# A change to a kernel

A Trainium2 kernel in Tile. Each change is traced through the code before it is run; then its result is given, and at the end why.

## The inputs

From the reference program:

~~~python
kernel_name = 'mk_gnn_preln_d1_gnn_r8_bad59f'
def setup_inputs(seed: int=0):
    np.random.seed(seed)
    _w = jnp.asarray
    def _rec_inputs():
        import jax
        import jax.numpy as jnp
        _gk = jax.random.key(seed)
        x = -0.0003713 + 1 * jax.random.normal(jax.random.fold_in(_gk, 1), (12500, 256), jnp.float32)
        src = jax.random.randint(jax.random.fold_in(_gk, 2), (200000,), 0, 12500, jnp.int32)
        dst = jnp.minimum((12500 * jax.random.uniform(jax.random.fold_in(_gk, 3), (200000,)) ** 2.0).astype(jnp.int32), 99999)
        _o = jnp.argsort(dst, stable=True)
        src = src[_o]
        dst = dst[_o]
        return (x, src, dst)
    x, src, dst = _rec_inputs()
    def _L0_gnn_setup():
        import jax, jax.numpy as jnp
        import numpy as np
        N, HID, HEADS = (6250, 256, 8)
        D = HID // HEADS
        E = 100000
        def _gnn_layer(x, edge_index, Wq, bq, Wk, bk, Wv, bv, Wskip, bskip, gamma, beta):
            n = x.shape[0]
            src, dst = (edge_index[0], edge_index[1])
            q = (x @ Wq + bq).reshape(n, HEADS, D)
            k = (x @ Wk + bk).reshape(n, HEADS, D)
            v = (x @ Wv + bv).reshape(n, HEADS, D)
            logits = jnp.einsum('ehd,ehd->eh', q[dst], k[src]) / jnp.sqrt(jnp.float32(D))
            seg_max = jax.ops.segment_max(logits, dst, num_segments=n)
            expv = jnp.exp(logits - seg_max[dst])
            denom = jax.ops.segment_sum(expv, dst, num_segments=n)
            attn = expv / denom[dst]
            agg = jax.ops.segment_sum(attn[:, :, None] * v[src], dst, num_segments=n)
            out = agg.reshape(n, HID) + (x @ Wskip + bskip)
            h = jax.nn.gelu(out, approximate=False)
            y = x + h
            mu = jnp.mean(y, axis=-1, keepdims=True)
            var = jnp.var(y, axis=-1, keepdims=True)
            return (y - mu) / jnp.sqrt(var + 1e-05) * gamma + beta
        key = jax.random.key(seed)
        ks = jax.random.split(key, 12)
        s = 0.02
        x = jax.random.normal(ks[0], (N, HID), dtype=jnp.float32)
        edge_index = jax.random.randint(ks[1], (2, E), 0, N, dtype=jnp.int64)
        Wq = jax.random.normal(ks[2], (HID, HID), dtype=jnp.float32) * s
        bq = jnp.zeros((HID,), dtype=jnp.float32)
        Wk = jax.random.normal(ks[3], (HID, HID), dtype=jnp.float32) * s
        bk = jnp.zeros((HID,), dtype=jnp.float32)
        Wv = jax.random.normal(ks[4], (HID, HID), dtype=jnp.float32) * s
        bv = jnp.zeros((HID,), dtype=jnp.float32)
        Wskip = jax.random.normal(ks[5], (HID, HID), dtype=jnp.float32) * s
        bskip = jnp.zeros((HID,), dtype=jnp.float32)
        gamma = jnp.ones((HID,), dtype=jnp.float32)
        beta = jnp.zeros((HID,), dtype=jnp.float32)
        return {'x': x, 'edge_index': edge_index, 'Wq': Wq, 'bq': bq, 'Wk': Wk, 'bk': bk, 'Wv': Wv, 'bv': bv, 'Wskip': Wskip, 'bskip': bskip, 'gamma': gamma, 'beta': beta}
    _L0_gnn_all = _L0_gnn_setup()
    _L0_gnn_in = {k: v for k, v in _L0_gnn_all.items() if k in ('Wq', 'bq', 'Wk', 'bk', 'Wv', 'bv', 'Wskip', 'bskip', 'gamma', 'beta')}
    del _L0_gnn_all
    return {'x': x, 'src': src, 'dst': dst, 'L0_gnn_Wq': _L0_gnn_in['Wq'], 'L0_gnn_bq': _L0_gnn_in['bq'], 'L0_gnn_Wk': _L0_gnn_in['Wk'], 'L0_gnn_bk': _L0_gnn_in['bk'], 'L0_gnn_Wv': _L0_gnn_in['Wv'], 'L0_gnn_bv': _L0_gnn_in['bv'], 'L0_gnn_Wskip': _L0_gnn_in['Wskip'], 'L0_gnn_bskip': _L0_gnn_in['bskip'], 'L0_gnn_gamma': _L0_gnn_in['gamma'], 'L0_gnn_beta': _L0_gnn_in['beta']}
~~~

## The kernel

This version passes the check below. Parts that the changes do not touch are left out, as marked.

~~~python
import bisect
import math
from contextlib import ExitStack
import concourse.bass as bass
import concourse.tile as tile
from concourse import mybir
from concourse._compat import with_exitstack
# ... lines 8 to 13 stand in the diff
AF = mybir.ActivationFunctionType
OP = mybir.AluOpType
# ... lines 16 to 21 left out
PSUM = bass.MemoryType.PSUM
DRAM = bass.MemoryType.DRAM
P = 128
HEADS = 8
BIG = 1.0e38
OFF = 1 << 20
EPS = 1e-5
S = 8
K = 3
CH = K * P
WN = 64
NARROW = {0: 0, 2: 32, 1: 64, 3: 96}
WNN = 32
USED = {WNN: 30, WN: 60}
FIN_FIRST, WALKED = 15, 47
HALF = P // 2
SURE = 51
DENSE = 16
SKIP = 6128
FIRST = 72
RUNS = (16, 7, 6, 5, 5, 4, 4, 4, 4, 3, 3, 3, 3, 3, 3, 3)
ROUNDS = ((0, 4), (4, 8), (8, 12), (12, 16))
# ... lines 44 to 49 stand in the diff
NOWHERE = 96.0
IN_RANGE = "every node's number in the tables made on the chip is clamped to the list of nodes"
@with_exitstack
def gnn_kernel(ctx: ExitStack, tc: tile.TileContext, x, src, dst, Wq, bq, Wk, bk, Wv, bv,
               Wskip, bskip, gamma, beta, out):
    nc = tc.nc
    N, HID = x.shape
    E = src.shape[0]
# ... lines 58 to 60 left out
    KV = 2 * HID
    NBLK = N // P + 1
    NP = NBLK * P
    NB = next(n for n in (7, 6, 5, 4, 3, 2, 1) if NBLK % n == 0)
    assert HID % P == 0 and NP + P <= OFF and NBLK <= P and N > P
    dram = ctx.enter_context(tc.tile_pool(name="dram", bufs=1, space=DRAM))
# ... lines 67 to 72 stand in the diff
    w_q = consts.tile([P, KC, HID], F32, name="w_q")
    one_row = consts.tile([3, P], BF16, name="one_row")
    b_q3 = consts.tile([3, HID], BF16, name="b_q3")
# ... lines 76 to 82 stand in the diff
        return nc.sync.dma_start(t, w.rearrange("(c p) n -> p c n", p=P))
    def rows(t, a, queue=nc.scalar):
        return queue.dma_start(t, bass.AP(tensor=a.tensor, offset=a.offset,
                                          ap=[[0, t.shape[0]], [1, HID]]))
    def pieces(b3, b, scale):
        with tc.tile_pool(name="pcs", bufs=1) as pool:
            left = pool.tile([3, 3, HID], F32, name="left")
            t = pool.tile([3, 3, HID], BF16, name="piece")
            own = pool.tile([3, 3], F32, name="piece_of")
            nc.gpsimd.iota(own, pattern=[[-1, 3]], base=0, channel_multiplier=1,
# ... lines 93 to 113 left out
        ps = psum.tile([P, KC, P], F32, name="ps_t")
# ... lines 115 to 118 left out
    def norm_stats(pool, t, mean, rstd):
        n = t.shape[1]
        st = pool.tile([P, n, 6], F32, name="st")
        mv = pool.tile([P, n, 2], F32, name="mv")
# ... lines 123 to 128 left out
    def project(plan, check):
# ... lines 130 to 134 left out
        group = [g for g, n in enumerate(sizes) for _ in range(n)]
        def aside(zero, biases):
            nc.gpsimd.dma_start(h_tab[NP:, :], zero)
            rows(gam, gamma, nc.gpsimd)
# ... lines 139 to 145 stand in the diff
            for _ in range(LATER):
                yield 1
            yield from make_near(tc, near, near_n)
        with tc.tile_pool(name="proj_c", bufs=1) as cpool, \
                tc.tile_pool(name="proj", bufs=2) as pool, \
                tc.tile_pool(name="proj_ps", bufs=2, space=PSUM) as psum:
            def load():
                g = len(x_in)
# ... lines 154 to 156 left out
                xt = pool.tile([P, 4, HID], F32, name="x_in", bufs=5)[:, :n, :]
# ... lines 158 to 167 left out
            def measure(i):
                g = group[i]
                b, n = i - starts[g], sizes[g]
                if b == 0:
                    st = pool.tile([P, 4, 6], F32, name="st", bufs=3)
                    mv = pool.tile([P, 4, 2], F32, name="mv", bufs=4)[:, :n, :]
# ... lines 174 to 183 left out
            def scales(g):
                _, mv, nr, sd = at[g]
                nc.vector.reciprocal(nr[:, :, 1], sd)
                nc.vector.scalar_tensor_tensor(nr[:, :, 0], mv[:, :, 0], -1.0, nr[:, :, 1],
                                               op0=OP.mult, op1=OP.mult)
            def normalise(i):
# ... lines 190 to 194 left out
                nc.scalar.activation(h_of[g][:, b, :], x_in[g][:, b, :], AF.Relu,
                                     scale=nr[:, b, 1:2], bias=nr[:, b, 0:1])
# ... lines 197 to 202 stand in the diff
                ps = psum.tile([P, KC, P], F32, name="ps_t")
                h = h_of[group[i]][:, i - starts[group[i]], :]
                for c in range(KC):
                    nc.tensor.transpose(ps[:, c, :], h[:, c * P:(c + 1) * P], ident)
                hT = pool.tile([P, KC, P], F32, name="hT", bufs=4)
                nc.scalar.copy(hT, ps)
                return hT
            x_in, at, h_of, turned = [], {}, {}, {}
# ... lines 211 to 216 stand in the diff
            for t, w in ((w_kv[:, :, :HID], Wk), (w_kv[:, :, HID:], Wv)):
# ... lines 218 to 224 stand in the diff
                nc.tensor.transpose(warm[:, 0, :], ident, ident)
            measured = summed = counted = scaled = normalised = ahead = 0
            rooted, waiting, full, ends = [], [], [], [a + n for a, n in zip(starts, sizes)]
            filler, rest = aside(zero, biases), 0
            def stats(g):
# ... lines 230 to 258 left out
            for i in range(NBLK):
# ... lines 260 to 294 left out
                nc.vector.tensor_tensor(kvo[:, b, :], ps_kv, b_kv, op=OP.add)
                if b == n - 1:
# ... lines 297 to 303 stand in the diff
                        normal_to(4)
                        turn_to(3)
                    if i == 1:
                        stats(3)
# ... lines 308 to 311 left out
                    if i == 3:
                        stats(4)
# ... lines 314 to 320 left out
                if rest == 0:
                    rest = next(plan, NBLK)
# ... lines 323 to 327 left out
    def queries(q_tab):
        with tc.tile_pool(name="qry", bufs=2) as pool, \
                tc.tile_pool(name="qry_ps", bufs=2, space=PSUM) as psum:
# ... lines 331 to 358 left out
        rstd = pool.tile([P, n], F32, name="rstd2")
# ... lines 360 to 369 left out
    NST = next(n for n in range(K, P)
               if S * ((n - 1) * (CH - 1) + KL * P - 1) >= E - SKIP + ROOM)
# ... lines 372 to 375 left out
    pl = ctx.enter_context(tc.tile_pool(name="plan", bufs=1))
# ... lines 377 to 379 left out
    own = pl.tile([P, KC, HEADS], F32, name="own_heads")
# ... lines 381 to 384 left out
    pen_tab = dram.tile([NST, 2, S, CH + 1], BF16, name="pen_tab")
    run_tab = dram.tile([P, SIDE * sum(RUNS) + P], F32, name="run_tab")
    cnt_tab = dram.tile([P, NBLK, DENSE], I16, name="cnt_tab")
    with tc.tile_pool(name="pln", bufs=1) as pool, tc.tile_pool(name="pln_e", bufs=1) as ep, \
            tc.tile_pool(name="pln_ps", bufs=1, space=PSUM) as psum:
        with tc.manual_schedule():
            project(*make_plan(tc, pool, ep, psum, src, dst, N, HOLDS, NST, NT, dram, ident,
                               flag, idx, d0_row, slot_row, e_tab, pen_tab, run_tab, own))
    fits = nc.values_load(flag[0:1, 0:1], min_val=0, max_val=1)
    many = nc.values_load(flag[0:1, 2:3], min_val=0, max_val=1)
# ... lines 395 to 402 stand in the diff
        queries(q_tab)
        walk_partitions(tc, src, dst, N, NP, HID, ident, flag, q_tab, kv_tab, gtab, dram)
        with tc.tile_pool(name="gfin", bufs=2) as pool, \
                tc.tile_pool(name="gfin_c", bufs=1) as cpool, \
                tc.tile_pool(name="gfin_ps", bufs=2, space=PSUM) as psum:
            b_s = cpool.tile([P, HID], F32, name="b_s")
            bet = cpool.tile([P, HID], F32, name="bet")
            for t, a in ((b_s, bskip), (bet, beta)):
# ... lines 411 to 437 left out
    return bass.AP(tensor=a.tensor, offset=a.offset + first + n - 1, ap=[a.ap[0], [-1, n]])
def fetch_edges(nc, t, a, E, C):
    full, rest = divmod(E, C)
# ... lines 441 to 474 left out
    nc.gpsimd.dma_start(hd_d, bass.AP(tensor=dst.tensor, offset=dst.offset + SKIP + HOLDS - SPARE - 1,
                                      ap=[[HOLDS, S - 1], [1, SPARE + 2]]))
# ... lines 477 to 494 left out
    nc.gpsimd.iota(own, pattern=[[-P // D, own.shape[1]], [1, HEADS]], base=0,
                   channel_multiplier=0, allow_small_or_imprecise_dtypes=True)
# ... lines 497 to 499 left out
    step = pool.tile([NST, 1], F32, name="step")
    nc.gpsimd.iota(step, pattern=[[0, 1]], base=0, channel_multiplier=STEP,
                   allow_small_or_imprecise_dtypes=True)
    slot = pool.tile([NST, CH], F32, name="slot_n")
    nc.gpsimd.iota(slot, pattern=[[1, CH]], base=0, channel_multiplier=0,
                   allow_small_or_imprecise_dtypes=True)
# ... lines 506 to 510 left out
    nc.gpsimd.dma_start(hd, bass.AP(tensor=hd_d.tensor, offset=hd_d.offset,
                                  ap=[[0, NST], [SPARE + 2, S - 1], [1, SPARE + 2]]))
    nc.gpsimd.dma_start(ld, bass.AP(tensor=dst.tensor, offset=dst.offset + E - 1,
                                  ap=[[0, NST], [1, 1]]))
# ... lines 515 to 551 left out
        less = pool.tile([P, DENSE + 1, FIRST], BF16, name="less", tag="dch")
        part = pool.tile([P, DENSE + 1], BF16, name="part")
# ... lines 554 to 582 left out
        ps = psum.tile([P, DENSE + 1], F32, name="ps_w")
# ... lines 584 to 596 left out
        at = pool.tile([NST, S], F32, name="at_f")
# ... lines 598 to 604 left out
        last = pool.tile([NST, S], F32, name="last")
# ... lines 606 to 687 left out
        nc.vector.tensor_tensor(d0, d0, last, op=OP.min)
# ... lines 689 to 694 left out
        nc.vector.tensor_tensor(turn, turn, last, op=OP.min)
# ... lines 696 to 709 left out
        nc.gpsimd.dma_start(d0_row, bass.AP(tensor=d0_d.tensor, offset=d0_d.offset,
                                          ap=[[0, 1], [1, NST * S]]))
# ... lines 712 to 778 left out
        line = pool.tile([1, 3, S], F32, name="line")
# ... lines 780 to 811 left out
        done = ep.tile([1, 2, F], F32, name="done2", tag="chk_d")
        done, more_b = done[:, 0], done[:, 1]
# ... lines 814 to 829 left out
        nc.vector.tensor_scalar(full, done, float(P), None, op0=OP.is_ge)
# ... lines 831 to 842 left out
        one = pool.tile([1, F], F32, name="one", tag="ge_t")
# ... lines 844 to 859 left out
        nc.gpsimd.dma_start(wide, bass.AP(tensor=gvu_d.tensor, offset=gvu_d.offset,
                                        ap=[[0, P], [F, 3], [1, F]]))
# ... lines 862 to 868 left out
        ps = psum.tile([2, P], F32, name="ps_w")
# ... lines 870 to 907 left out
        ps = psum.tile([1, 3, P], F32, name="ps_w")
# ... lines 909 to 926 left out
def make_near(tc, near, near_n):
    nc = tc.nc
    wide = S * WN
    with tc.tile_pool(name="near", bufs=1) as pool:
# ... lines 931 to 944 left out
        for out, cols in ((near, wide), (near_n, near_n.shape[1])):
# ... lines 946 to 985 left out
            if cols < wide:
                ends = pool.tile([6 * S, 1], F32, name="near_e")
                nc.gpsimd.tensor_sub(ends, pick[:, 3:4], pick[:, 5:6])
                for a, w in ((0, WNN), (P, WN)):
                    first = slice(a, a + 4 * w, w)
                    nc.gpsimd.tensor_scalar(out[:, first], grp[:, first], ends, None,
# ... lines 992 to 998 stand in the diff
    SUMS = HID + HEADS
# ... lines 1000 to 1002 left out
    NT = table.shape[1]
    NPAIR = slot_row.shape[1]
    tab = table.rearrange("s n d -> (s n) d")
    NB2 = (h_tab.shape[0] - WN) // (2 * P)
    NR = sum(RUNS)
    latest, stored_out = {}, {}
    def twice(b, n=2):
        return b[:, None, :].to_broadcast([3, n, HID])
# ... lines 1011 to 1013 left out
    def keep(ins):
        before = latest.get(ins.ins.engine)
        if before is not None:
            behind(ins, before)
        latest[ins.ins.engine] = ins.ins.name
        return ins
# ... lines 1020 to 1026 left out
    class Pair:
        own, depth, room = "", 2, None
# ... lines 1029 to 1082 left out
        def skip(self, part=None):
            if not part:
                self.ps = self.ps_o()
                self.keep(nc.tensor.matmul(self.ps, one_row, twice(b_s3), start=True, stop=False,
                                           skip_group_check=True))
# ... lines 1088 to 1095 left out
        def gelu(self):
            self.keep(nc.scalar.activation(self.g, self.ps, AF.Gelu))
        def stats(self):
            self.keep(nc.vector.tensor_add(self.g, self.g, self.h))
            self.measured(self.g)
        def measured(self, g):
            st = self.pool.tile([P, 2, 6], F32, name="st" + self.own)
            self.mv = self.pool.tile([P, 2, 2], F32, name="mv" + self.own, bufs=self.depth)
            for b in range(2):
                self.keep(nc.vector.bn_stats(st[:, b, :], g[:, b, :]))
            for b in range(2):
# ... lines 1107 to 1116 stand in the diff
            for b in range(2):
                self.keep(nc.scalar.activation(self.g[:, b, :], self.g[:, b, :], AF.Identity,
                                               scale=self.rstd[:, b:b + 1],
                                               bias=self.nm[:, b:b + 1]))
        def centred(self):
            for b in range(2):
# ... lines 1123 to 1150 stand in the diff
            if self.nodes is None:
                self.found()
            self.put(self.two(out, self.nodes[b]), self.block(self.y, b), queue)
        def put(self, rows, y, queue):
            before = latest[queue.engine] if self.keep is keep else None
            ins = self.keep(queue.dma_start(rows, y))
            if before in stored_out:
                behind(ins, stored_out[before])
            if before:
                stored_out[ins.ins.name] = stored_out.get(before, before)
            tc.declare_no_dep(ins.ins, group="stores", reason="a node's row is the same in every block")
            tc.add_to_no_dep_group("stores", ins.ins)
    class Half(Pair):
        own, depth = "_l", 4
# ... lines 1165 to 1175 left out
        def spare(self, n):
            return self.room[:, 2 * SUMS + 4 * HID:][:, :n]
# ... lines 1178 to 1197 left out
        def store(self, part, queue=nc.sync):
            self.put(self.rows_of(out, self.nodes[part]), self.parts(self.y)[part], queue)
    rest = []
    with ExitStack() as es:
        def pool_of(name, bufs, **kw):
            return es.enter_context(tc.tile_pool(name=name, bufs=bufs, **kw))
        one = pool_of("wk1", 1)
        gath = pool_of("gath", 6)
        early = pool_of("early", 3)
        hold = pool_of("hold", 2)
        hot = pool_of("hot", 2)
# ... lines 1209 to 1211 left out
        hot_ps = pool_of("hot_ps", 2, space=PSUM)
        xt_ps = pool_of("xt_ps", 1, space=PSUM)
        ag_ps = pool_of("ag_ps", 1, space=PSUM)
        ones = one.tile([P, 1], F32, name="ones")
# ... lines 1216 to 1221 stand in the diff
        low = one.tile([P, P], BF16, name="low")
        less_b = one.tile([P, 1], F32, name="less_b")
        nc.vector.memset(pin, BIG)
        wden = []
        for i in range(2):
            t = one.tile([P, S, HEADS], F32, name=f"wden{i}")
            nc.vector.memset(t, 1.0)
# ... lines 1229 to 1238 stand in the diff
        def where(s):
            return (0, NARROW[s], WNN) if s in NARROW else (s // 2 - 1, s % 2 * WN, WN)
        def prefetch(c):
            g = step[c]
            g["et"] = early.tile([6 * S, CH], BF16, name="et")
            keep(nc.sync.dma_start(g["et"], e_tab[c]))
        def penalties(c):
            g = step[c]
            g["pen"] = early.tile([P, CH + 1], BF16, name="pen", bufs=2)
            keep(nc.sync.dma_start(g["pen"], bass.AP(
# ... lines 1249 to 1261 left out
        def turn_windows(c, part):
            g = step[c]
            tiles = (range(1), range(1, 3))[part]
            ps = hot_ps.tile([P, 2, KC, P], F32, name="ps_hot")[:, :len(tiles)]
            for r, i in enumerate(tiles):
                for k in range(KC):
                    keep(nc.tensor.transpose(ps[:, :, k, r::2] if part else ps[:, 0, k, :],
                                             g["hw"][:, i, k * P:(k + 1) * P], ident))
            turns(latest[PE], (1, 2)[part])
            g["hwT"] = hold.tile([P, 2, KC, P], F32, name="hwT", bufs=1)[:, :len(tiles)]
# ... lines 1272 to 1281 stand in the diff
            for b in range(n):
                for k in range(KC):
# ... lines 1284 to 1290 stand in the diff
                ins = nc.gpsimd.indirect_dma_start(
                    out=t[:, s, :], out_offset=None, in_=kv_tab[:, :],
                    in_offset=bass.IndirectOffsetOnAxis(ap=idx[:, s, j, c:c + 1], axis=0))
# ... lines 1294 to 1298 left out
        waiting = []
# ... lines 1300 to 1306 left out
        def turns(behind, n=1):
            for _ in range(n):
                if waiting:
                    gather_row(*waiting.pop(0), behind)
        def gather_next(c, j):
            if c + 2 < NST and j < tiles_of(c + 2):
                t = gath.tile([P, S, KV], F32, name="kv")
                step[c + 2].setdefault("kv", []).append(t)
# ... lines 1315 to 1321 stand in the diff
            turns(latest[PE], (1, 0, 0, 2)[i])
            keep(nc.scalar.activation(step[c]["to_e"][:, i, :], ps[:, :CH], AF.Relu, scale=-1.0,
                                      bias=ones))
        def hot_n(c, j):
            n = near_n.shape[1]
            if j == 0:
                step[c]["to_n"] = (hot.tile([P, K, n], F32, name="to_n", bufs=1) if c < NST - 1
                                   else done[0].spare(n)[:, None, :])
            ps = hot_ps.tile([P, S * WN], F32, name="ps_hot")[:, :n]
# ... lines 1331 to 1333 left out
            keep(nc.scalar.activation(step[c]["to_n"][:, j, :], ps, AF.Relu, scale=-1.0,
                                      bias=ones))
        def spread(c, j, half):
# ... lines 1337 to 1347 stand in the diff
            g = step[c]
            assert all(row[1:3] != (c, j) for row in waiting)
            k = g["kv"][j][:, 4 * half:4 * half + 4, :HID].rearrange("p (a b) d -> p a b d", a=2)
            keep(nc.vector.tensor_tensor(k, g["qe", half].rearrange("p b a d -> p a b d"), k,
# ... lines 1352 to 1418 left out
        def add_up(c, i, tiles=range(K)):
# ... lines 1420 to 1424 left out
                g["ps", i] = (hot_ps.tile([P, 2 * HID], F32, name="ps_hot")
                              if i == 1 or i == 2 and c > NST - 3 else
                              ag_ps.tile([P, 2 * HID], F32, name="ps_a"))[:, :SUMS]
# ... lines 1428 to 1470 left out
        rest = due[NST]
        extra = [m for m in rest if m >= SURE]
        rest = [m for m in rest if m < SURE]
# ... lines 1474 to 1517 left out
            ps = hot_ps.tile([P, KC, DENSE], F32, name="ps_hot")
# ... lines 1519 to 1524 left out
            ps = hot_ps.tile([P, KC, KC, P], F32, name="ps_hot")
# ... lines 1526 to 1531 left out
            ps = hot_ps.tile([P, KC, DENSE], F32, name="ps_hot")
# ... lines 1533 to 1545 left out
            ps = hot_ps.tile([P, KC + 1, P], F32, name="ps_hot")
# ... lines 1547 to 1579 left out
                ps = hot_ps.tile([P, KC, 2, P], F32, name="ps_hot")
# ... lines 1581 to 1592 left out
                ps = hot_ps.tile([P, 2 * P], F32, name="ps_hot")
# ... lines 1594 to 1607 left out
                self.ps = hot_ps.tile([P, 2, P], F32, name="ps_hot")
# ... lines 1609 to 1617 left out
                self.ps = hot_ps.tile([P, KC, P + 1], F32, name="ps_hot")
# ... lines 1619 to 1624 left out
        def dense_rows(c):
# ... lines 1626 to 1632 left out
            ps = hot_ps.tile([P, KC + 1, P], F32, name="ps_hot")
# ... lines 1634 to 1639 left out
            ps = hot_ps.tile([P, SUMS], F32, name="ps_hot")[:DENSE]
            for h in range(HEADS):
# ... lines 1642 to 1645 left out
                for k in range(KC):
                    keep(nc.tensor.matmul(ps[:, cols], z[:, k * P + h * DENSE:k * P + (h + 1) * DENSE],
                                          wv[:, k, own_cols], start=False, stop=k == KC - 1,
                                          skip_group_check=True))
                keep(nc.tensor.matmul(ps[:, h:h + 1], den[:, at], ones[0:1, :], start=True,
                                      stop=True, skip_group_check=True))
            keep(nc.scalar.copy(row, ps[:, HEADS:]))
            keep(nc.scalar.copy(weight, ps[:, :HEADS]))
            yield
            keep(nc.sync.dma_start(table[0, :DENSE, HEADS:], row))
            keep(nc.sync.dma_start(table[0, :DENSE, :HEADS], weight))
            yield
# ... lines 1658 to 1663 stand in the diff
        prefetch(1)
        windows(1)
# ... lines 1666 to 1669 left out
        tiles = [None] * -(-NR // FOUR)
        counts = counted(tiles)
        def count(upto):
            nonlocal_next = count.next
            while nonlocal_next is not None and nonlocal_next < upto:
                tiles[nonlocal_next] = marks(runs, nonlocal_next)
# ... lines 1676 to 1679 left out
            hot_e(0, i)
        count(4)
# ... lines 1682 to 1687 stand in the diff
            spread(0, 0, half)
        count(12)
# ... lines 1690 to 1695 stand in the diff
        for i in range(S // 2):
            hot_e(1, i)
        gather(1, 0, latest[ACT])
        for j in range(K - 1):
            for half in range(2):
                times(0, j, half)
                spread(0, j + 1, half)
            count(len(tiles) if j else 16)
# ... lines 1704 to 1709 left out
        done, banks = [], {}
        def room(i, parts=2):
            if i % 2 == 0:
                room.tile = gath.tile([P, S, KV], F32, name="kv").rearrange("p s d -> p (s d)")
            half = S * KV // parts
# ... lines 1715 to 1739 left out
        for c in range(NST - 1):
            a = dense(c)
            pair_next = None
            if c in due:
                pair_next = Pair(fin, due[c][0],
                                 lambda: hot_ps.tile([P, 2, KC, P], F32, name="ps_hot"),
# ... lines 1746 to 1750 left out
            if c == NST - 2:
# ... lines 1752 to 1754 left out
                for each in (c, c + 1):
# ... lines 1756 to 1764 stand in the diff
                for half in range(2):
                    times(c, K - 1, half)
                    spread(c + 1, 0, half)
# ... lines 1768 to 1772 left out
                    a.turn()
# ... lines 1774 to 1781 stand in the diff
                    if c == NST - 2:
                        halves_of(HALF, last_nodes, last_rows)
                        done[2].fetch_h()
# ... lines 1785 to 1790 left out
                if before and c < NST - 2:
# ... lines 1792 to 1818 left out
                a.turn()
# ... lines 1820 to 1827 stand in the diff
            if c == ONCE[1]:
# ... lines 1829 to 1832 left out
            if before:
                before.scale()
                before.store(0)
# ... lines 1836 to 1877 left out
            next(ending, None)
# ... lines 1879 to 1885 stand in the diff
                a.add()
# ... lines 1887 to 1896 left out
            if pair:
# ... lines 1898 to 1903 stand in the diff
            turn_windows(c + 2, 1)
            if c + 3 < NST:
# ... lines 1906 to 1921 stand in the diff
            add_up(c, 0, range(K - 1))
            penalties(c + 2)
            hot_e(c + 2, 3)
            before, pair = pair, pair_next
# ... lines 1926 to 1928 left out
        assert all(next(e, None) is None for e in (making, ending)) and count.next is None
        a, c = NST - 2, NST - 1
        assert pair and before and not pair_next and len(done) == 4
        older, early_two, last = pair, done[:2], done[2:]
# ... lines 1933 to 1939 stand in the diff
            p.fetch_sums("whole")
        for p in (before, older):
            p.found(keep)
        older.divisors()
        older.divide(nc.gpsimd)
# ... lines 1945 to 1947 left out
        older.skip()
# ... lines 1949 to 1953 left out
        for p in early_two:
            p.fetch_x(nc.gpsimd)
        hot_n(c, 0)
        older.add()
        early_two[0].turn()
# ... lines 1959 to 1961 left out
        turn_back(c)
# ... lines 1963 to 1976 stand in the diff
        for i in range(3):
# ... lines 1978 to 2009 left out
        last[1].skip()
        last[0].skip()
        for b in range(2):
            before.store(b)
        last[0].fetch_sums()
        last[1].fetch_sums(queue=nc.gpsimd)
        last[1].fetch_x(nc.gpsimd)
        older.centred()
        for p in early_two:
# ... lines 2019 to 2025 stand in the diff
            def held(ins):
                return keep(ins) if ins.ins.engine in (SP, ACT) else ins
            with tc.If(many > 0):
                for n, m in enumerate(extra):
                    p = Pair(fin, m, lambda: hot_ps.tile([P, 2, KC, P], F32, name="ps_hot"),
                             lambda: ag_ps.tile([P, 2 * HID], F32, name="ps_a").rearrange(
                                 "p (b d) -> p b d", b=2), held)
# ... lines 2033 to 2043 stand in the diff
                p.divide()
# ... lines 2045 to 2057 stand in the diff
            p.root()
# ... lines 2059 to 2065 stand in the diff
def walk_partitions(tc, src, dst, N, NP, HID, ident, flag, q_tab, kv_tab, table, dram):
    nc = tc.nc
    E = src.shape[0]
    KV = kv_tab.shape[1]
# ... lines 2070 to 2072 left out
    T = 8
    C = -(-E // (P * T)) * T
    NCHUNK = C // T
    NBLK = NP // P
# ... lines 2077 to 2083 left out
    with tc.tile_pool(name="zero", bufs=1) as pool:
# ... lines 2085 to 2097 left out
    same = edge.tile([P, C], F32, name="same")
    slot = edge.tile([P, C], I32, name="slot")
    label = edge.tile([P, 2], F32, name="label")
    with tc.tile_pool(name="prep", bufs=1) as pool:
# ... lines 2102 to 2107 left out
        own = pool.tile([P, 1], F32, name="own")
        nc.gpsimd.iota(own, pattern=[[0, 1]], base=NP, channel_multiplier=1,
                       allow_small_or_imprecise_dtypes=True)
# ... lines 2111 to 2113 left out
        nc.vector.scalar_tensor_tensor(d, first, own, d, op0=OP.mult, op1=OP.add)
# ... lines 2115 to 2201 left out
        part = (firsts, prev_a[:, T, :])
        labT = pool.tile([P, 2, P], F32, name="labT")
        ps = psum.tile([P, 2, P], F32, name="ps_lab")
# ... lines 2205 to 2233 left out
        step = pool.tile([P, P], F32, name="step")
        nc.gpsimd.iota(step, pattern=[[-1, P]], base=0, channel_multiplier=1,
                       allow_small_or_imprecise_dtypes=True)
# ... lines 2237 to 2239 left out
        before = pool.tile([P, 2, P], F32, name="before")
# ... lines 2241 to 2268 left out
        step = one.tile([P, P], F32, name="s_step")
        nc.gpsimd.iota(step, pattern=[[1, P]], base=0, channel_multiplier=-1,
                       allow_small_or_imprecise_dtypes=True)
        above = one.tile([P, P], F32, name="above")
        below = one.tile([P, P], F32, name="below")
        nc.vector.tensor_scalar(above, step, 0.0, None, op0=OP.is_gt)
        nc.vector.tensor_scalar(below, step, 0.0, None, op0=OP.is_lt)
        ones = one.tile([P, P], F32, name="ones")
        nc.vector.memset(ones, 1.0)
        part = one.tile([P, C], I32, name="part")
# ... lines 2279 to 2304 left out
        nc.tensor.matmul(ps_a, above, base, start=True, stop=True)
# ... lines 2306 to 2330 left out
            at = two.tile([P, 1], I32, name="at")
# ... lines 2332 to 2364 left out
~~~

## The check

Each version is built for the chip and then run in the instruction-level simulator with its race detector on. The run must end, and the outputs must be finite and agree with the reference within bounds. A version can fail by a data race, a semaphore race, a deadlock, NaN or inf, wrong values, a read of memory that it has not written, or a refusal by the build. The simulator fills memory that was never written with NaN and refuses most reads of bytes that still belong to an earlier tile. Tile gives a tile its slot at its first write; tiles of one tag take their slots in the order in which the code first writes them, while other ready work may be reordered; a deadlock over slots is found when the kernel is built.

## Change 1, to the kernel above

~~~diff
--- before.py
+++ after.py
@@ -8,6 +8,7 @@
 from concourse.bass import ds
 from concourse.masks import make_identity
 F32 = mybir.dt.float32
+F32R = mybir.dt.float32r
 BF16 = mybir.dt.bfloat16
 I16 = mybir.dt.int16
 I32 = mybir.dt.int32
@@ -44,6 +45,7 @@
 SIDE, FOUR = 2, 4
 ONCE = (2, 51)
 START, WARM = 4, 18
+QBUFS = 2, 2
 LANDED, GATHERED, ASIDE, LATER = 2, 4, 12, 14
 PAD = 127.0
 ROOM = 128
@@ -67,6 +69,7 @@
     consts = ctx.enter_context(tc.tile_pool(name="consts", bufs=1))
     h_tab = dram.tile([NP + WN, HID], F32, name="h_tab")
     kv_tab = dram.tile([NP, KV], F32, name="kv_tab")
+    xb_tab = dram.tile([NP, HID], F32, name="xb_tab")
     ident = consts.tile([P, P], F32, name="ident")
     make_identity(nc, ident)
     w_s = consts.tile([P, KC, HID], F32, name="w_s")
@@ -76,7 +79,6 @@
     b_s3 = consts.tile([3, HID], BF16, name="b_s3")
     nc.vector.memset(one_row, 1.0)
     gam = consts.tile([P, HID], F32, name="gam")
-    b_o3 = consts.tile([3, HID], BF16, name="b_o3")
     eps = consts.tile([P, 1], F32, name="eps")
     nc.vector.memset(eps, EPS)
     def weights(t, w):
@@ -139,7 +141,7 @@
             for t, w in ((w_q, Wq), (w_s, Wskip)):
                 weights(t, w)
             qscale = 1.0 / math.sqrt(D)
-            for i, (b3, scale) in enumerate(((b_q3, qscale), (b_s3, 1.0), (b_o3, 1.0))):
+            for i, (b3, scale) in enumerate(((b_q3, qscale), (b_s3, 1.0))):
                 yield from pieces(b3, biases[:, i, :], scale)
             nc.vector.tensor_scalar(w_q, w_q, qscale, None, op0=OP.mult)
             yield 1
@@ -197,6 +199,10 @@
                 if b == n - 1:
                     nc.sync.dma_start(h_tab[starts[g] * P:(starts[g] + n) * P, :]
                                       .rearrange("(p b) d -> p b d", p=P), h_of[g])
+                    nc.gpsimd.tensor_add(x_in[g], x_in[g],
+                                         beta_all[:, None, :].to_broadcast([P, n, HID]))
+                    nc.gpsimd.dma_start(xb_tab[starts[g] * P:(starts[g] + n) * P, :]
+                                        .rearrange("(p b) d -> p b d", p=P), x_in[g])
                     for _ in range(1 + (g == 1) * (5 - 3)):
                         load()
             def turn(i):
@@ -211,6 +217,7 @@
             load()
             w_kv = cpool.tile([P, KC, 2 * HID], F32, name="w_kv")
             b_kv = cpool.tile([P, 2 * HID], F32, name="b_kv")
+            beta_all = cpool.tile([P, HID], F32, name="beta_all")
             biases = cpool.tile([3, 3, HID], F32, name="biases")
             zero = cpool.tile([WN, HID], F32, name="zero")
             nc.vector.memset(zero, 0.0)
@@ -218,7 +225,7 @@
                 nc.scalar.dma_start(t, w.rearrange("(c p) n -> p c n", p=P))
             for _ in range(2):
                 load()
-            for t, a in ((b_kv[:, :HID], bk), (b_kv[:, HID:], bv)):
+            for t, a in ((b_kv[:, :HID], bk), (b_kv[:, HID:], bv), (beta_all, beta)):
                 rows(t, a)
             warm = psum.tile([P, KC, P], F32, name="ps_t")
             for _ in range(WARM):
@@ -297,7 +304,7 @@
                     nc.sync.dma_start(kv_tab[starts[g] * P:(starts[g] + n) * P, :]
                                       .rearrange("(p b) d -> p b d", p=P), kvo)
                 if i == START:
-                    for j, a in enumerate((bq, bskip, beta)):
+                    for j, a in enumerate((bq, bskip)):
                         rows(biases[:, j, :], a, nc.sync)
                 if i < START:
                     if i == 0:
@@ -395,8 +402,8 @@
     with tc.If(fits > 0) as branch:
         table = dram.tile([S, NT, SUMS], F32, name="table")
         walk_streams(tc, N, HID, NST, KL, many, ident, idx, d0_row, slot_row, near, near_n, e_tab, pen_tab,
-                     h_tab, kv_tab, table, x, out, w_q, w_s, one_row, b_q3, b_s3, b_o3,
-                     gam, beta, eps, run_tab, cnt_tab, own, Wk, bk, Wv, bv)
+                     h_tab, kv_tab, table, xb_tab, out, w_q, w_s, one_row, b_q3, b_s3,
+                     gam, eps, run_tab, cnt_tab, own, Wk, bk, Wv, bv)
     with branch.Else():
         gtab = dram.tile([NP + P, SUMS + HEADS], F32, name="gtab")
         q_tab = dram.tile([NP, HID], F32, name="q_tab")
@@ -992,7 +999,7 @@
                                             op0=OP.mult)
             yield 1
 def walk_streams(tc, N, HID, NST, KL, many, ident, idx, d0_row, slot_row, near, near_n, e_tab, pen_tab, h_tab,
-                 kv_tab, table, x, out, w_q, w_s, one_row, b_q3, b_s3, b_o3, gam, beta, eps,
+                 kv_tab, table, x, out, w_q, w_s, one_row, b_q3, b_s3, gam, eps,
                  run_tab, cnt_tab, own, Wk, bk, Wv, bv):
     nc = tc.nc
     KV = kv_tab.shape[1]
@@ -1107,10 +1114,10 @@
                 self.keep(nc.vector.bn_aggr(self.mv[:, b, :], st[:, b, :]))
         def root(self):
             self.rstd = self.pool.tile([P, 2], F32, name="rstd" + self.own, bufs=self.depth)
-            self.keep(nc.scalar.activation(self.rstd, self.mv[:, :, 1], AF.Sqrt, bias=eps))
+            self.keep(nc.scalar.activation(self.rstd, self.mv[:, :, 1], AF.Ln, bias=eps))
+            self.keep(nc.scalar.activation(self.rstd, self.rstd, AF.Exp, scale=-0.5))
         def factors(self):
             self.nm = self.pool.tile([P, 2], F32, name="nm" + self.own, bufs=self.depth)
-            self.keep(nc.vector.reciprocal(self.rstd, self.rstd))
             self.keep(nc.vector.scalar_tensor_tensor(self.nm, self.mv[:, :, 0], -1.0, self.rstd,
                                                      op0=OP.mult, op1=OP.mult))
         def normal(self):
@@ -1123,28 +1130,15 @@
                 self.keep(nc.vector.scalar_tensor_tensor(
                     self.g[:, b, :], self.g[:, b, :], self.mv[:, b, 0:1], gam,
                     op0=OP.subtract, op1=OP.mult))
-        def raised(self, beta):
-            self.keep(nc.gpsimd.tensor_add(self.x, self.x,
-                                           beta[:, None, :].to_broadcast([P, 2, HID])))
-            self.xb = self.x
-        def inverse(self):
-            self.keep(nc.vector.reciprocal(self.rstd, self.rstd))
         def placed(self):
             for b in range(2):
                 self.keep(nc.vector.scalar_tensor_tensor(
-                    self.y[:, b, :], self.g[:, b, :], self.rstd[:, b:b + 1], self.xb[:, b, :],
+                    self.y[:, b, :], self.g[:, b, :], self.rstd[:, b:b + 1], self.x[:, b, :],
                     op0=OP.mult, op1=OP.add))
-        def shifted(self):
-            self.xb = hot_ps.tile([P, 2, HID], F32, name="ps_hot")
-            self.keep(nc.tensor.matmul(self.xb, one_row, twice(b_o3), start=True, stop=False,
-                                       skip_group_check=True))
-            for b in range(2):
-                self.keep(nc.tensor.matmul(self.xb[:, b, :], ident, self.x[:, b, :], start=False,
-                                           stop=True, skip_group_check=True))
         def scale(self, first=nc.vector, then=nc.vector):
             self.keep(first.tensor_mul(self.g, self.g,
                                        gam[:, None, :].to_broadcast([P, 2, HID])))
-            self.keep(then.tensor_add(self.y, self.g, self.xb))
+            self.keep(then.tensor_add(self.y, self.g, self.x))
         def found(self, order=lambda ins: None):
             self.nodes = loaded(slot_row[0:1, self.m, 0:2], N - P, order)
         def store(self, b, queue=nc.sync):
@@ -1216,6 +1210,8 @@
         nc.vector.memset(ones, 1.0)
         low0 = one.tile([SH, 1], F32, name="low0")
         nc.vector.memset(low0, -BIG)
+        less = one.tile([P, P], F32R, name="less")
+        nc.scalar.activation(less, ident, AF.Copy, scale=-1.0)
         pin = one.tile([P, 2 * P + 2], F32, name="pin")
         keys = one.tile([P, KC, P], F32, name="keys")
         acc = one.tile([P, KC, P + 1], F32, name="acc")
@@ -1229,10 +1225,9 @@
             wden.append(t)
         def nodes(c):
             return loaded(d0_row[0:1, c * S:(c + 1) * S], N - 1)
-        dummy = one.tile([1, 2], F32, name="dummy")
-        nc.vector.memset(dummy, 1.0)
-        def table_of(function):
-            keep(nc.scalar.activation(dummy[:, 1:2], dummy[:, 0:1], function))
+        def table_of(name):
+            keep(nc.scalar.preload_act_table_set(name))
+        GELU, EXP = "gelu_and_others", "natural_log_exp_and_others"
         def tiles_of(c):
             return KL if c == NST - 1 else K
         step = [dict() for _ in range(NST + 3)]
@@ -1272,10 +1267,8 @@
             keep(nc.scalar.copy(g["hwT"], ps))
         def queries(c, part):
             g = step[c]
-            if part == 0:
-                g["qw"] = hold.tile([P, 3, HID], F32, name="qw")
-            tiles = (slice(0, 1), slice(1, 3))[part]
-            n = tiles.stop - tiles.start
+            n = part + 1
+            g["qw", part] = hold.tile([P, 2, n, HID], F32R, name=f"qw{part}", bufs=QBUFS[part])
             ps = hot_ps.tile([P, 2, HID], F32, name="ps_hot")[:, :n]
             keep(nc.tensor.matmul(ps, one_row, twice(b_q3, n), start=True, stop=False,
                                   skip_group_check=True))
@@ -1284,7 +1277,14 @@
                     keep(nc.tensor.matmul(ps[:, b, :], g["hwT"][:, b, k, :], w_q[:, k, :],
                                           start=False, stop=k == KC - 1, skip_group_check=True))
             turns(latest[PE], (0, 1)[part])
-            keep(nc.scalar.copy(g["qw"][:, tiles, :], ps))
+            keep(nc.scalar.copy(g["qw", part][:, 0], ps))
+            g["rest"] = ps
+        def remainders(c, part):
+            g = step[c]
+            ps = g.pop("rest")
+            keep(nc.tensor.matmul(ps, less, g["qw", part][:, 0], start=False, stop=True,
+                                  skip_group_check=True))
+            keep(nc.scalar.copy(g["qw", part][:, 1], ps))
         def gather(c, j, behind=None):
             t = gath.tile([P, S, KV], F32, name="kv")
             for s in range(S):
@@ -1315,7 +1315,7 @@
                 waiting.extend((t, c + 2, j, s) for s in range(S))
         def hot_e(c, i):
             if i == 0:
-                step[c]["to_e"] = hot.tile([P, S // 2, CH], F32, name="to_e")
+                step[c]["to_e"] = hot.tile([P, S // 2, CH], F32R, name="to_e")
             ps = hot_ps.tile([P, S * WN], F32, name="ps_hot")
             keep(nc.tensor.matmul(ps[:, :CH], near[:, i * P:(i + 1) * P], step[c]["et"],
                                   start=True, stop=True))
@@ -1337,11 +1337,13 @@
             g = step[c]
             ps = qe_ps.tile([P, 2, 2, HID], F32, name="ps_qe")
             for a in range(2):
-                for b in range(2):
-                    r = slice(b * WN, (b + 1) * WN)
-                    keep(nc.tensor.matmul(ps[:, b, a, :],
-                                          g["to_e"][r, 2 * half + a, j * P:(j + 1) * P],
-                                          g["qw"][r, (half + a) * half, :], start=True, stop=True))
+                for i in range(2):
+                    for b in range(2):
+                        r = slice(b * WN, (b + 1) * WN)
+                        keep(nc.tensor.matmul(ps[:, b, a, :],
+                                              g["to_e"][r, 2 * half + a, j * P:(j + 1) * P],
+                                              g["qw", half][r, i, a * half, :], start=i == 0,
+                                              stop=i == 1))
             g["qe", half] = ps
             turns(latest[PE], ((1, 1), (1, 2), (1, 1))[j][half])
         def times(c, j, half):
@@ -1658,6 +1660,7 @@
         assert ONCE[1] - ONCE[0] == NB2 and ONCE[1] < FIN_FIRST + WALKED
         def dense(c):
             return Dense(c - ONCE[0], c) if ONCE[0] <= c < ONCE[1] else None
+        table_of(EXP)
         prefetch(0)
         runs = listed_runs()
         windows(0)
@@ -1682,6 +1685,7 @@
         for part in range(2):
             turn_windows(0, part)
             queries(0, part)
+            remainders(0, part)
         gather(0, 1, latest[ACT])
         count(8)
         for half in range(2):
@@ -1690,6 +1694,7 @@
         for part in range(2):
             turn_windows(1, part)
             queries(1, part)
+            remainders(1, part)
         for j in range(2, K):
             gather(0, j, latest[ACT])
         windows(2)
@@ -1756,9 +1761,6 @@
                     step[each]["nodes"] = loaded(d0_row[0:1, each * S:(each + 1) * S], N - 1, keep,
                                                  (SP, ACT))
                 halves_of(0, last_nodes, last_rows)
-                beta_all = done[1].spare(HID)
-                keep(nc.sync.dma_start(beta_all, bass.AP(tensor=beta.tensor, offset=beta.offset,
-                                                         ap=[[0, P], [1, HID]])))
                 for p in done:
                     p.fetch_h()
             if c == NST - 2:
@@ -1774,8 +1776,6 @@
                 if before:
                     before.factors()
                     before.normal()
-                    if c < NST - 2:
-                        before.shifted()
                 total(c, K - 1)
                 if c:
                     weigh(c - 1, K - 1)
@@ -1820,8 +1820,6 @@
             if before:
                 before.factors()
                 before.normal()
-            if before:
-                before.shifted()
             total(c, K - 1)
             spread(c + 1, 0, 0)
             spread(c + 1, 0, 1)
@@ -1879,7 +1877,7 @@
             if a:
                 a.sums()
             if pair:
-                table_of(AF.Gelu)
+                table_of(GELU)
             if pair:
                 pair.skip(0)
             if a:
@@ -1898,6 +1896,7 @@
                 pair.add()
             next(making, None)
             hot_e(c + 2, 0)
+            remainders(c + 2, 0)
             ahead = dense(c + 1)
             if ahead:
                 ahead.load()
@@ -1906,16 +1905,16 @@
                 prefetch(c + 3)
             if pair:
                 pair.gelu()
+                table_of(EXP)
             next(ending, None)
             turn(c + 1, 1)
             if pair:
                 pair.stats()
             if pair:
-                table_of(AF.Sqrt)
                 pair.root()
-                table_of(AF.Exp)
             queries(c + 2, 1)
             hot_e(c + 2, 1)
+            remainders(c + 2, 1)
             next(making, None)
             spread(c + 1, K - 1, 1)
             hot_e(c + 2, 2)
@@ -1933,7 +1932,6 @@
         halves = slice(0, S // 2), slice(S // 2, S)
         for p, i in zip(done, (1, 3, 2, 0)):
             own_bank(p, i)
-        before.raised(beta_all)
         before.scale(nc.gpsimd, nc.gpsimd)
         last[1].fetch_h()
         for p in early_two:
@@ -1963,14 +1961,11 @@
         weigh(a, 2, halves[0])
         early_two[0].divisors()
         early_two[0].divide(nc.gpsimd)
-        table_of(AF.Gelu)
+        table_of(GELU)
         older.gelu()
         older.stats()
         early_two[1].divisors()
         early_two[1].divide(nc.gpsimd)
-        older.raised(beta_all)
-        for p in early_two:
-            p.raised(beta_all)
         for i in range(3):
             add_up(a, i, range(1, 2))
         products(c)
@@ -2019,7 +2014,7 @@
             p.more(nc.vector)
             p.measure()
             p.centred()
-        table_of(AF.Sqrt)
+        table_of(EXP)
         for p in [older] + early_two:
             p.root()
         if extra:
@@ -2033,11 +2028,11 @@
                     p.own, p.room = "_m", room(2 * n, 1)
                     p.fetch(held)
                     for stage in (p.turn, p.skip, p.divisors, p.divide, p.add, p.gelu,
-                                  p.stats, p.root, p.factors, p.normal, p.shifted, p.scale):
+                                  p.stats, p.root, p.factors, p.normal, p.scale):
                         stage()
                     for b in range(2):
                         p.store(b)
-        table_of(AF.Gelu)
+        table_of(GELU)
         for p in (older, early_two[0], last[0], early_two[1], last[1]):
             if p in last:
                 p.divisors()
@@ -2045,13 +2040,10 @@
                 p.add()
                 p.gelu()
             else:
-                p.inverse()
                 p.placed()
                 for part in range(2 if p is older else 4):
                     p.store(part, nc.sync if p is older else nc.gpsimd)
-        for p in last:
-            p.shifted()
-        table_of(AF.Sqrt)
+        table_of(EXP)
         for p in last:
             p.more(nc.vector)
             p.measure()
@@ -2059,7 +2051,6 @@
         for p in last:
             p.centred()
         for p in last:
-            p.inverse()
             p.placed()
             for part in range(4):
                 p.store(part, nc.sync if p is last[0] or part == 3 else nc.scalar)
~~~

### Trace

1. Hunks, in order.
 - `F32R` and `QBUFS = 2, 2` are added. `xb_tab` [NP, HID] is a new DRAM tile. `b_o3` goes, with its `pieces` and its load.
 - `normalise`: when `b == n - 1`, GpSimd adds `beta_all` into `x_in[g]` in place and a GpSimd-queue DMA stores it to `xb_tab`.
 - `beta_all` [P, HID] is added in `proj_c`, loaded by `rows` on the scalar queue.
 - `walk_streams` gets `xb_tab` as its `x` and loses `b_o3` and `beta`.
 - `root` becomes Ln then Exp(-0.5). The reciprocal in `factors` and `inverse` go. `raised` and `shifted` go, and `placed`/`scale` read `self.x`.
 - `less` (minus identity, F32R) is added. `table_of` becomes a table preload by set name.
 - `qw` splits into `qw0`/`qw1`, each holding a rounded part and a remainder. `remainders` continues the `ps_hot` bank of `queries`. `to_e` becomes F32R.
 - `spread` runs two accumulating matmuls per output.
 - Calls are placed or removed to match.

2. The `xb_tab` rows. The store uses `starts[g] * P:(starts[g] + n) * P` with `"(p b) d -> p b d"`, the mapping of the `h_tab` store just above from `h_of[g]`. `h_of[g][:, b, :]` is made from `x_in[g][:, b, :]` block for block, so row r of `xb_tab` holds x[r] + beta. With N = 12500, NBLK = 98 and NP = 12544, so all rows are covered. `found` caps nodes at N - P, so a 128-row fetch ends at 12500 at most.

3. Does the in-place add destroy x before its last reader? The group's statistics precede its `nr`, and the Relu of the group's last block is issued just above `if b == n - 1`. The add comes after, and Tile tracks that write-after-read. The DMA reads the sum on its own tracked dependency. `beta_all` is written by `rows(t, a)` before the block loop. The add takes SBUF operands only, so GpSimd may run it.

4. Slots of `x_in`, `bufs=5`. Three loads come first. Group 0's normalising loads one more (4), and group 1's loads 1 + 2 = 3 (7). Thereafter group g's call loads tile g + 5, taking the slot of group g. That load now waits for the add and the `xb_tab` store, both issued before the `load()` in the same call. Every wait points backwards in program order, so a cycle does not arise here; the cost is time.

5. Biases. `enumerate((bq, bskip))` fills rows j = 0, 1 and `pieces` reads `biases[:, i, :]` for i = 0, 1. Row 2 is neither written nor read. The Else branch loads `bet` from the kernel's own `beta`, so it does not need `b_o3`.

6. `root`. First rstd = ln(var + eps), then exp(-0.5·rstd) = 1/sqrt(var + eps), which is already the inverse. `factors` forms -mean·rstd, and `normal` uses rstd as scale. `placed` computes g·rstd + x after `centred` has formed (g - mean)·gamma. Both printed `inverse` calls are gone, so no value is inverted twice. The in-place Ln to Exp on ACT is a read after write that Tile synchronises. The shapes [P, 2] agree.

7. Is beta counted once? Previously `raised` or `shifted` supplied it; all printed calls of both are removed, including the tuple in the `many` block, and `x` supplies it now. `last` formerly read a PSUM `xb`; now it reads its fetched SBUF `x`, after `last[1].fetch_x(nc.gpsimd)` for one, while the fetch for `last[0]` lies in omitted lines. The old `beta_all` in `done[1].spare(HID)` loses both its DMA and its readers.

8. Table sets. The Trainium skill's ScalarE page says `natural_log_exp_and_others` holds both exp and ln, and that cheap functions such as relu, copy and identity are in every set. The order `table_of(GELU)`, `gelu`, `table_of(EXP)`, `root` matches. In the `many` block Gelu, Ln and Exp have no preload, but the same page says a compiler pass places a load before each activation needing one. Whether the builder's `preload_act_table_set` returns an object with `.ins`, as `keep` needs, is not visible.

9. `queries` then `remainders`, part 0: n = 1, ps is [P, 1, 256] fp32, 1 KiB of one bank. Part 1: n = 2, 512 columns, the bank's whole 2 KiB. The first matmul has `start=True` over every column, so the written bits are set. The scalar copy rounds q into `qw[:, 0]` without touching the bits. Then `less` times the rounded q, with `start=False`, adds -q_r onto q, leaving q - q_r. `less` [128, 128] and the moving operand [128, n, 256] are both F32R and were written as F32R. The second copy stores the remainder. PE waits for the first copy both for its operand and for the bank, so no ACT read meets the PE write.

10. Can another `ps_hot` user take the bank meanwhile? The tile's last accessor is now the second copy, so its slot is held until then. In the main loop part 1 runs `queries`, `hot_e(c + 2, 1)`, `remainders`: two tiles in `bufs=2`, with the next allocation after. In the prologue `remainders` directly follows `queries`. For part 0, the call of `queries(c + 2, 0)` and the body behind `next(making, None)` are in omitted lines. If `making` takes one `ps_hot` between, `hot_e` would be a third allocation, served by the slot `making` freed where slots come from the free pool. The printed lines do not show a blocking order.

11. `g["rest"]`: popped once per `queries`. Part 1's `queries` is printed after `remainders(c + 2, 0)`, so part 0's entry is not overwritten.

12. `spread`. ps [P, 2, 2, 256] fp32 is 4 KiB; index b strides 2 KiB, one bank each. For a = 0: i = 0 starts banks 0 and 1, i = 1 accumulates in both. Then a = 1 starts: the bits of the whole bank clear, but a = 0's columns are finished and only bits are cleared, not data. Row tiles 0-63 and 64-127 write different banks, avoiding the collision between row tiles. Indices: half 0 reads `a * 0 = 0`; half 1 reads 0, 1, equal to the old tiles 1, 2. Sum: `to_e`·(q_r + remainder) = q, since `to_e` is meant as an exact selector from Relu.

13. Life of `qw`. In iteration c, `spread(c + 1, K - 1, 1)` follows `queries(c + 2, 1)`: steps c+1 and c+2 are live, two buffers. Step c+3's tile comes an iteration later, after that read. Two suffice.

14. Space. `qw` was 3 KiB × 2; now 2 × 2 + 4 × 2 = 12 KiB, plus 512 B for `less`, minus `b_o3` (512 B) and the 8-byte `dummy`. Growth is 6 KiB per partition; the total cannot be formed from the printed lines.

15. Weighing. No certain fault was found. The riskiest new access is the `start=False` matmul in `remainders` onto a bank already copied out; `g["rest"] = ps` with the later second copy holds its slot, and the opening `start=True` matmul sets all its bits. What remains open includes slot order around part 0 and the space total. The forecast is a pass.

Verdict before the run: it passes the check (chance of passing: 75 in 100).

### Result

The version passed the check. It also gave the right result on a Trainium2 chip.

## Why change 1 passed

A near version deadlocked:

~~~text
DeadlockException: Deadlock detected!
Tile qw0_2698 (needed by I-2703, InstTensorCopy from kernel.py::1281) is waiting for a slot of tag 'qw0' (without tag= or offset=, a tile's tag is its name) of pool 'hold' (bufs=1); all of that tag's slots are held by qw0_2567.
If the tiles on a line above must be live at the same time, raise bufs= for their tag or give some of them another tag.
  line 2349, in kernel: with _tile.TileContext(nc) as tc:
~~~

From that version to this one (the hunks that bear on the fault; 9 others are left out):

~~~diff
--- before.py
+++ after.py
@@ -46,5 +46,5 @@
 ONCE = (2, 51)
 START, WARM = 4, 18
-QBUFS = 1, 2
+QBUFS = 2, 2
 LANDED, GATHERED, ASIDE, LATER = 2, 4, 12, 14
 PAD = 127.0
~~~

The fragile place is the life of `qw0`. In the printed prologue `queries(0, part)` and `remainders(0, part)` fill step 0's tile, `queries(1, part)` and `remainders(1, part)` fill step 1's, and only then does `spread(0, j + 1, half)` read step 0's tile again for j = 0 and 1. Both tiles must live together. `QBUFS = 2, 2` gives the second one a slot.

The near version had `QBUFS = 1, 2`. Its message names tag `qw0`, `bufs=1`, and a copy I-2703 waiting while `qw0_2567` holds the only slot; the copy is likely `keep(nc.scalar.copy(g["qw", part][:, 0], ps))`. Which pair of steps it was is not named; the prologue pair is likely. The cycle there: the copy waits for the slot, the slot for `spread(0, 1, 0)`, those matmuls stand on PE behind the one in `remainders(1, 0)` because `keep` chains each engine's instructions, and that matmul reads what the copy writes.

The rule, from the code and the message: a tag needs as many slots as tiles that are live at once in the fixed order. Two are enough, since step 2's `qw0` comes after step 0's last `spread`. The 9 other hunks are not printed; the note above the diff counts them as not bearing on the fault.

The trace in hindsight. The forecast was right. Step 13 decided it, with "two buffers": steps c+1 and c+2 overlap, which is the near version's fault. It walked only the half-1 reader, so strictly `qw1`; the printed prologue shows the same overlap for `qw0`, with no later overlap of three there. Recounted: NP 12544, loads 3, 4, 7, 4 KiB of `ps_qe`, 12 KiB of `qw`, growth of about 6 KiB all hold. 

Steps 7, 10 and 14 left points to omitted lines: the fetch for `last[0]`, what runs around part 0, and the space total. Step 8 left open what `preload_act_table_set` returns. Step 12 took `to_e` as an exact selector. The build and the check settle the space, slot order and return value; the chip run gave the right result too.

To carry over. When a change splits a tile into separately tagged tiles with their own `bufs`, list for each tag the last reader of the old tile and the first writer of the next in the fixed engine order, prologue included, and count the tiles live at once.
